# A change to a kernel

A Trainium2 kernel in Tile for eight cores. Each change is traced through the code before it is run; then its result is given, and at the end why.

## The inputs

From the reference program:

~~~python
kernel_name = 'mk_prb_d1_jaxref_r8_792660'
~~~

The reference program's inputs, by name, type and shape, before any split over the cores:

~~~text
L0_attn_resid: bfloat16 [4, 1024, 256]
L0_attn_norm_w: bfloat16 [256]
L0_attn_skip_w: bfloat16 [512, 256]
L0_attn_in_w: bfloat16 [512, 256]
L0_attn_conv_w: bfloat16 [512, 4]
L0_attn_conv_b: bfloat16 [512]
L0_attn_wd1: bfloat16 [128, 512]
L0_attn_wd2: bfloat16 [512, 128]
L0_attn_wd2_b: bfloat16 [512]
L0_attn_wB: bfloat16 [16, 512]
L0_attn_wC: bfloat16 [16, 512]
L0_attn_A_log: bfloat16 [512, 16]
L0_attn_W_D: bfloat16 [512]
L0_attn_out_w: bfloat16 [256, 512]
L0_ffn_Wr: bfloat16 [256, 8]
L0_ffn_W1: bfloat16 [8, 256, 512]
L0_ffn_V1: bfloat16 [8, 256, 512]
L0_ffn_W2: bfloat16 [8, 512, 256]
~~~

## The kernel

This version passes the check below.

~~~python
import concourse.bass as bass
import concourse.tile as tile
from concourse import mybir
from concourse.libnrt import PhysicalAddress, get_dma_mask_from_physical, logical_to_physical_core_id
F32 = mybir.dt.float32
BF16 = mybir.dt.bfloat16
U32 = mybir.dt.uint32
I32 = mybir.dt.int32
ACT = mybir.ActivationFunctionType
ALU = mybir.AluOpType
AX = mybir.AxisListType
ET = mybir.EngineType
L = 1024
D = 256
E = 512
EH = 256
N = 16
NE = 8
FF = 512
EPS = 1e-5
CHUNKS = [(0, 256), (256, 512), (768, 256)]
NCH = len(CHUNKS)
NG = 4
NB = 15
def input_shard_spec():
    return {
        "L0_attn_resid": (("core_a", "core_b"), None, None),
        "L0_attn_skip_w": ("hbm", None),
        "L0_attn_wd2": ("hbm", None),
        "L0_attn_wd2_b": ("hbm",),
        "L0_attn_A_log": ("hbm", None),
        "L0_attn_W_D": ("hbm",),
    }
def kernel(tc, ins, outs):
    from contextlib import ExitStack
    with ExitStack() as st:
        _body(tc, ins, outs, st)
def _body(tc, ins, outs, st):
    nc = tc.nc
    out = outs[0]
    x_in = ins["L0_attn_resid"]
    pid = nc.partition_id()
    j = pid % 2
    def pool(name, bufs=1):
        return st.enter_context(tc.sbuf_pool(name=name, bufs=bufs))
    def psum(name, bufs):
        return st.enter_context(tc.psum_pool(name=name, bufs=bufs))
    cp = pool("const")
    sm = pool("small", 1)
    dap = pool("dap", 8)
    hp = pool("hp", 4)
    hpp = pool("hpp", 4)
    mp = pool("moe", 3)
    slp = pool("slp", 5)
    wep = pool("wep", 4)
    cbp = pool("cbp", 5)
    dgp = pool("dgp", 5)
    dr = st.enter_context(tc.tile_pool(name="dram", bufs=1, space=bass.MemoryType.DRAM))
    ps_mm = psum("psmm", 4)
    ps_b = psum("psb", 2)
    ps_y = psum("psy", 1)
    yrecv = [cp.tile([128, 2, n // 2], BF16, name=f"yrecv{c}") for c, (t0, n) in enumerate(CHUNKS)]
    gath = [dr.tile([8, n // 2, D], BF16, name=f"gath{c}") for c, (t0, n) in enumerate(CHUNKS)]
    ident = cp.tile([128, 128], BF16, name="ident")
    zero = cp.tile([128, 512], BF16, name="zero")
    nc.vector.memset(zero[:], 0.0)
    nc.gpsimd.memset(ident[:], 1.0)
    nc.gpsimd.affine_select(out=ident[:], in_=ident[:], compare_op=ALU.is_equal, fill=0.0,
                            base=0, pattern=[[-1, 128]], channel_multiplier=1)
    for c, (t0, n) in enumerate(CHUNKS):
        nc.gpsimd.dma_start(out=gath[c][:].rearrange("r (i p) d -> p r i d", p=128).rearrange("p r i d -> p (r i) d"),
                            in_=zero[:, 0:D].unsqueeze(1).to_broadcast([128, n // 32, D]))
    cc = st.enter_context(tc.collective(
        replica_groups=[list(range(8))],
        shared_outs=[t[:] for t in yrecv] + [t[:] for t in gath],
        sems=2 * NCH))
    st.enter_context(tc.manual_schedule(engines={ET.PE, ET.Activation, ET.DVE}))
    def ctile(shape, dt, name):
        return cp.tile(shape, dt, name=name)
    dma = nc.sync.dma_start
    adma = nc.scalar.dma_start
    xa = ctile([128, 8, D], BF16, "xa")
    xv = x_in[0].rearrange("(i p) d -> p i d", p=128)
    inw = ctile([128, 4, D], BF16, "inw")
    nw = ctile([128, 2], BF16, "nw")
    cw = ctile([128, 4, 4], BF16, "cw")
    alog = ctile([128, 2, N], BF16, "alog")
    cb = ctile([128, 4], BF16, "cb")
    wd1 = ctile([128, E], BF16, "wd1")
    wbc = ctile([32, E], BF16, "wbc")
    wd2 = ctile([128, 2, 128], BF16, "wd2")
    wd2b = ctile([128, 2], BF16, "wd2b")
    skw = ctile([128, 2, D], BF16, "skw")
    wD = ctile([128, 2], BF16, "wD")
    xo = ctile([128, 4, D], BF16, "xo")
    wr = ctile([128, 2, NE], BF16, "wr")
    outw = ctile([128, 2, E], BF16, "outw")
    dma(out=xa[:, 0:2, :], in_=xv[:, 0:2, :])
    adma(out=inw[:], in_=ins["L0_attn_in_w"].rearrange("(i p) d -> p i d", p=128))
    dma(out=nw[:], in_=ins["L0_attn_norm_w"].rearrange("(k p) -> p k", p=128))
    adma(out=cw[:], in_=ins["L0_attn_conv_w"].rearrange("(i p) k -> p i k", p=128))
    dma(out=xa[:, 2:8, :], in_=xv[:, 2:8, :])
    adma(out=alog[:], in_=ins["L0_attn_A_log"].rearrange("(i p) n -> p i n", p=128))
    dma(out=wd1[:], in_=ins["L0_attn_wd1"][:, :])
    dma(out=wbc[0:16, :], in_=ins["L0_attn_wB"][:, :])
    dma(out=wbc[16:32, :], in_=ins["L0_attn_wC"][:, :])
    dma(out=wd2[:], in_=ins["L0_attn_wd2"].rearrange("(i p) r -> p i r", p=128))
    dma(out=cb[:], in_=ins["L0_attn_conv_b"].rearrange("(i p) -> p i", p=128))
    dma(out=wd2b[:], in_=ins["L0_attn_wd2_b"].rearrange("(i p) -> p i", p=128))
    for c, (t0, n) in enumerate(CHUNKS):
        k = n // 256
        i0 = t0 // 256
        dma(out=xo[:, i0:i0 + k, :],
            in_=x_in[0, bass.ds(j * (n // 2) + t0, n // 2), :].rearrange("(i p) d -> p i d", p=128))
    dma(out=skw[:], in_=ins["L0_attn_skip_w"].rearrange("(i p) d -> p i d", p=128))
    dma(out=wD[:], in_=ins["L0_attn_W_D"].rearrange("(i p) -> p i", p=128))
    dma(out=wr[:], in_=ins["L0_ffn_Wr"].rearrange("(k p) e -> p k e", p=128))
    dma(out=outw[:], in_=ins["L0_attn_out_w"].rearrange("(i p) e -> p i e", p=128))
    irep = ctile([128, 128, NG], BF16, "irep")
    nc.gpsimd.memset(irep[:], 1.0)
    nc.gpsimd.affine_select(out=irep[:], in_=irep[:], compare_op=ALU.is_equal, fill=0.0,
                            base=0, pattern=[[-1, 128], [0, NG]], channel_multiplier=1)
    ones = ctile([128, 128], BF16, "ones")
    nc.vector.memset(ones[:], 1.0)
    epsb = ctile([128, 1], F32, "epsb")
    nc.vector.memset(epsb[:], EPS)
    eps2b = ctile([128, 1], F32, "eps2b")
    nc.vector.memset(eps2b[:], EPS * EPS)
    iota8 = ctile([128, 4, 8], F32, "iota8")
    for e in range(8):
        nc.gpsimd.memset(iota8[:, :, e:e + 1], float(e))
    thr = ctile([128, NE, 4], F32, "thr")
    for k in range(4):
        nc.gpsimd.memset(thr[:, :, k:k + 1], 128.0 * k + 0.5)
    iob = ctile([1, NB, NE], F32, "iob")
    for k in range(NB):
        nc.gpsimd.memset(iob[:, k:k + 1, :], k + 0.5)
    tri = ctile([128, 128], BF16, "tri")
    nc.gpsimd.memset(tri[:], 1.0)
    nc.gpsimd.affine_select(out=tri[:], in_=tri[:], compare_op=ALU.is_gt, fill=0.0,
                            base=0, pattern=[[1, 128]], channel_multiplier=-1)
    xs_d = dr.tile([NB * 128, D], BF16, name="xs_d")
    y_d = dr.tile([NB * 128, D], BF16, name="y_d")
    fill = nc.gpsimd.dma_start(out=xs_d[:].rearrange("(b p) d -> p b d", p=128),
                        in_=zero[:, 0:D].unsqueeze(1).to_broadcast([128, NB, D]))
    xin = ctile([128, 4, 3 + L], BF16, "xin")
    nc.gpsimd.memset(xin[:, :, 0:3], 0.0)
    rot = {"k": 0, "seq": [(ps_mm, "mm")] * 4 + [(ps_y, "py1")]}
    def banks(*seq):
        rot["seq"] = list(seq)
    def bank():
        rot["k"] += 1
        return rot["seq"][rot["k"] % len(rot["seq"])]
    def mm512():
        p, tag = bank()
        return p.tile([128, 512], F32, name="mm", tag=tag)
    def mmb():
        p, tag = bank()
        return p.tile([128, 1024], BF16, name="mmb", tag=tag)
    pw = ps_y.tile([128, 512], F32, name="pw", tag="py0")
    def warm(k):
        for _ in range(k):
            nc.tensor.matmul(pw[:], lhsT=zero[:, 0:128], rhs=zero[:], start=True, stop=True)
    warm(9)
    negA = ctile([128, 2, N], F32, "negA")
    def prep_negA():
        nc.scalar.activation(negA[:], alog[:], ACT.Exp)
        nc.vector.tensor_scalar(negA[:], negA[:], -1.0, None, op0=ALU.mult)
    mva = ctile([128, 8, 2], F32, "mva")
    s12 = ctile([128, 8], F32, "s12")
    rnT = ctile([128, 2, L], BF16, "rnT")
    rn = xa
    def stats(mv, xt, i):
        stt = sm.tile([128, nc.vector.BN_STATS_DIM], F32, name=f"bnst{i % 2}")
        nc.vector.bn_stats(stt[:], xt[:, i, :])
        nc.vector.bn_aggr(mv[:, i, :], stt[:])
    def front_stats(b0, b1):
        for i in range(b0, b1):
            stats(mva, xa, i)
    def front_sd(b0, b1):
        nc.scalar.activation(s12[:, b0:b1], mva[:, b0:b1, 1], ACT.Sqrt, bias=eps2b[:], scale=1.0 + EPS)
        nc.vector.reciprocal(s12[:, b0:b1], s12[:, b0:b1])
    def front_rn(b0, b1):
        for i in range(b0, b1):
            nc.vector.tensor_scalar(rn[:, i, :], xa[:, i, :], mva[:, i, 0:1], s12[:, i:i + 1],
                                    op0=ALU.subtract, op1=ALU.mult)
    def front_ln_b(b0, b1):
        pt = mmb()
        w = (b1 - b0) * 128
        for kk in range(2):
            for i in range(b0, b1):
                o = kk * w + (i - b0) * 128
                nc.tensor.transpose(pt[:, o:o + 128], rn[:, i, kk * 128:(kk + 1) * 128], ident[:])
        src = pt[:, 0:2 * w].rearrange("p (k t) -> p k t", k=2)
        if b0 in (0, 2):
            nc.vector.tensor_copy(rnT[:, :, b0 * 128:b1 * 128], src)
        else:
            nc.scalar.copy(rnT[:, :, b0 * 128:b1 * 128], src)
    nwf = ctile([128, 2], F32, "nwf")
    nc.vector.tensor_copy(nwf[:], nw[:])
    cbf = ctile([128, 4], F32, "cbf")
    wd2bf = ctile([128, 2], F32, "wd2bf")
    inwT = ctile([128, 2, E], BF16, "inwT")
    skwT = ctile([128, 2, EH], BF16, "skwT")
    dcw = ctile([128, 4, 4, 128], BF16, "dcw")
    wd1T = ctile([128, 4, 128], BF16, "wd1T")
    wbcT = ctile([128, 4, 32], BF16, "wbcT")
    wd2T = ctile([128, EH], BF16, "wd2T")
    dwD = ctile([128, 2, 128], BF16, "dwD")
    def prep_inw():
        for kk in range(2):
            pt = mmb()
            for i in range(4):
                nc.tensor.transpose(pt[:, i * 128:(i + 1) * 128], inw[:, i, kk * 128:(kk + 1) * 128], ident[:])
            if kk == 0:
                nc.scalar.activation(inwT[:, kk, :], pt[:, 0:512], ACT.Copy, scale=nwf[:, kk:kk + 1])
            else:
                nc.vector.tensor_scalar(inwT[:, kk, :], pt[:, 0:512], nwf[:, kk:kk + 1], None, op0=ALU.mult)
    def prep_dcw():
        for i in range(4):
            nc.gpsimd.affine_select(out=dcw[:, i, :, :], in_=cw[:, i, :].unsqueeze(2).to_broadcast([128, 4, 128]),
                                    compare_op=ALU.is_equal, fill=0.0, base=0, pattern=[[0, 4], [-1, 128]], channel_multiplier=1)
    def prep_wd():
        nc.vector.tensor_copy(cbf[:], cb[:])
        pt = mmb()
        for i in range(4):
            nc.tensor.transpose(pt[:, i * 128:(i + 1) * 128], wd1[:, i * 128:(i + 1) * 128], ident[:])
            nc.tensor.transpose(pt[:, 512 + i * 32:512 + (i + 1) * 32], wbc[:, i * 128:(i + 1) * 128], ident[0:32, 0:32])
        nc.vector.tensor_copy(wd1T[:].rearrange("p i r -> p (i r)"), pt[:, 0:512])
        nc.vector.tensor_copy(wbcT[:].rearrange("p i r -> p (i r)"), pt[:, 512:640])
        pt = mmb()
        for i in range(2):
            nc.tensor.transpose(pt[:, i * 128:(i + 1) * 128], wd2[:, i, :], ident[:])
        nc.vector.tensor_copy(wd2T[:], pt[:, 0:256])
        nc.vector.tensor_copy(wd2bf[:], wd2b[:])
        nc.gpsimd.affine_select(out=dwD[:], in_=wD[:].unsqueeze(2).to_broadcast([128, 2, 128]),
                                compare_op=ALU.is_equal, fill=0.0, base=0, pattern=[[0, 2], [-1, 128]], channel_multiplier=1)
    def prep_skip():
        pt = mmb()
        for kk in range(2):
            for i in range(2):
                nc.tensor.transpose(pt[:, (2 * kk + i) * 128:(2 * kk + i + 1) * 128],
                                    skw[:, i, kk * 128:(kk + 1) * 128], ident[:])
        for kk in range(2):
            nc.vector.tensor_scalar(skwT[:, kk, :], pt[:, kk * 256:256 + kk * 256], nwf[:, kk:kk + 1], None, op0=ALU.mult)
    carry = ctile([128, N, 2], F32, "carry")
    cdram = dr.tile([N, L], BF16, name="cdram")
    ctt = ctile([16, 512], BF16, "ctt")
    class Front:
        pass
    ft = {}
    def ftile(c, shape, dt, name):
        key = (name, c % 2)
        if key not in ft:
            ft[key] = pool(f"ft_{name}{c % 2}")
        return ft[key].tile(shape, dt, name=f"{name}{c % 2}")
    def front_steps(c):
        t0, n = CHUNKS[c]
        nb = n // 128
        fr = Front()
        fr.c = c
        steps = []
        def alloc():
            fr.xc = ftile(c, [128, 4, n], BF16, "xc")
            fr.g = ftile(c, [128, 2, n], BF16, "g")
            fr.r = ftile(c, [128, n], BF16, "r")
            fr.dl = ftile(c, [128, 2, n], F32, "dl")
            fr.ct = ctt[:, 0:n]
            fr.cbc = []
            fr.dg = []
            fr.bn = ftile(c, [128, nb, N], BF16, "bn")
            fr.u = ftile(c, [128, 2, n], BF16, "u")
            fr.uT = ftile(c, [128, nb, EH], BF16, "uT")
        def inproj(i):
            if i == 0:
                alloc()
            p = mm512()
            for kk in range(2):
                nc.tensor.matmul(p[:, 0:n], lhsT=inwT[:, kk, i * 128:(i + 1) * 128], rhs=rnT[:, kk, t0:t0 + n],
                                 start=kk == 0, stop=kk == 1)
            if c == 0 and i % 2 == 0:
                nc.vector.tensor_copy(xin[:, i, 3 + t0:3 + t0 + n], p[:, 0:n])
            else:
                nc.scalar.copy(xin[:, i, 3 + t0:3 + t0 + n], p[:, 0:n])
        def conv(i):
            p = mm512()
            for k in range(4):
                nc.tensor.matmul(p[:, 0:n], lhsT=dcw[:, i, k, :], rhs=xin[:, i, t0 + k:t0 + k + n],
                                 start=k == 0, stop=k == 3)
            nc.scalar.activation(fr.xc[:, i, :], p[:, 0:n], ACT.Silu, bias=cbf[:, i:i + 1])
        def skip(i):
            p = mm512()
            for kk in range(2):
                nc.tensor.matmul(p[:, 0:n], lhsT=skwT[:, kk, i * 128:(i + 1) * 128], rhs=rnT[:, kk, t0:t0 + n],
                                 start=kk == 0, stop=kk == 1)
            nc.scalar.activation(fr.g[:, i, :], p[:, 0:n], ACT.Silu)
        def rproj():
            p = mm512()
            for i in range(4):
                nc.tensor.matmul(p[:, 0:n], lhsT=wd1T[:, i, :], rhs=fr.xc[:, i, :], start=i == 0, stop=i == 3)
            nc.vector.tensor_copy(fr.r[:], p[:, 0:n])
        def cproj():
            p = mm512()
            for i in range(4):
                nc.tensor.matmul(p[0:16, 0:n], lhsT=wbcT[:, i, 16:32], rhs=fr.xc[:, i, :], start=i == 0, stop=i == 3)
            nc.vector.tensor_copy(fr.ct, p[0:16, 0:n])
            dma(out=cdram[:, t0:t0 + n], in_=fr.ct)
            for k in range(N // NG):
                t = cbp.tile([128, NG, n], BF16, name="cbc")
                dma(out=t[:], in_=cdram[k * NG:(k + 1) * NG, t0:t0 + n].unsqueeze(0).to_broadcast([128, NG, n]))
                fr.cbc.append(t)
        def bproj():
            p = mm512()
            for b in range(nb):
                for i in range(4):
                    nc.tensor.matmul(p[:, b * 16:(b + 1) * 16], lhsT=fr.xc[:, i, b * 128:(b + 1) * 128],
                                     rhs=wbcT[:, i, 0:16], start=i == 0, stop=i == 3)
            nc.vector.tensor_copy(fr.bn[:].rearrange("p b n -> p (b n)"), p[:, 0:nb * 16])
        def delta(i):
            p = mm512()
            nc.tensor.matmul(p[:, 0:n], lhsT=wd2T[:, i * 128:(i + 1) * 128], rhs=fr.r[:], start=True, stop=True)
            nc.scalar.activation(fr.dl[:, i, :], p[:, 0:n], ACT.Softplus, bias=wd2bf[:, i:i + 1])
        def umul():
            for i in range(2):
                nc.vector.tensor_mul(fr.u[:, i, :], fr.dl[:, i, :], fr.xc[:, bass.ds(j * 2 + i, 1), :].rearrange("p a t -> p (a t)"))
        def mkdg(k):
            t = dgp.tile([128, nb, 128, NG], BF16, name="dg")
            shp = [128, nb, 128, NG]
            nc.vector.tensor_tensor(t[:], irep[:].unsqueeze(1).to_broadcast(shp),
                                    fr.bn[:, :, k * NG:(k + 1) * NG].unsqueeze(2).to_broadcast(shp), op=ALU.mult)
            fr.dg.append(t)
        def utr():
            pt = mmb()
            for b in range(nb):
                for i in range(2):
                    nc.tensor.transpose(pt[:, b * 256 + i * 128:b * 256 + (i + 1) * 128],
                                        fr.u[:, i, b * 128:(b + 1) * 128], ident[:])
            if c == 0:
                nc.vector.tensor_copy(fr.uT[:].rearrange("p b e -> p (b e)"), pt[:, 0:nb * 256])
            else:
                nc.scalar.copy(fr.uT[:].rearrange("p b e -> p (b e)"), pt[:, 0:nb * 256])
        pre = [lambda i=i: inproj(i) for i in range(4)]
        silu = [lambda i=i: conv(i) for i in range(4)] + [lambda: skip(0), lambda: skip(1)]
        post = [rproj, lambda: delta(0), lambda: delta(1), cproj, bproj, lambda: mkdg(0), umul, utr]
        if c == 0:
            post = [rproj, bproj, lambda: mkdg(0), cproj, lambda: delta(0), lambda: delta(1), umul, utr]
        fr.mkdg = mkdg
        return fr, pre, silu, post
    y2s = [ctile([128, 2, 2, n // 2], BF16, f"y2_{c}") for c, (t0, n) in enumerate(CHUNKS)]
    class Scan:
        def __init__(self, fr, dve_q=()):
            self.fr = fr
            self.dve_q = dve_q
            self.das = {}
            self.next_exp = 0
            self.qs = {}
            self.pbs = {}
            self.acc_done = 0
            self.py = []
        def exps(self, upto):
            n = CHUNKS[self.fr.c][1]
            while self.next_exp <= min(upto, N - 1):
                p = self.next_exp
                for i in range(2):
                    if n == 512 or i == 0:
                        dat = dap.tile([128, 512], F32, name="da")
                    da = dat[:] if n == 512 else dat[:, i * n:(i + 1) * n]
                    nc.scalar.activation(da, self.fr.dl[:, i, :], ACT.Exp, scale=negA[:, i, p:p + 1])
                    self.das[p, i] = da
                self.next_exp += 1
        def dbx(self, k):
            if k in self.pbs or k >= 2 * N:
                return
            fr = self.fr
            n = CHUNKS[fr.c][1]
            p = k // 2
            pb = ps_b.tile([128, 512], F32, name="pb")
            for o, kk in ((0, k),) if n == 512 else ((0, 2 * p), (n, 2 * p + 1)):
                i = kk % 2
                for b in range(n // 128):
                    nc.tensor.matmul(pb[:, o + b * 128:o + (b + 1) * 128], lhsT=fr.uT[:, b, i * 128:(i + 1) * 128],
                                     rhs=fr.dg[p // NG][:, b, :, p % NG], start=True, stop=True)
                self.pbs[kk] = pb[:, o:o + n]
        def scan(self, k):
            fr = self.fr
            c = fr.c
            n = CHUNKS[c][1]
            p, i = k // 2, k % 2
            if i == 0:
                self.h = hpp.tile([128, 2, n], BF16, name="h")
            da = self.das.pop((p, i))
            nc.vector.tensor_tensor_scan(self.h[:, i, :], da, self.pbs[k],
                                         0.0 if c == 0 else carry[:, p, i:i + 1], ALU.mult, ALU.add)
            if i == 1:
                if p % NG == 1 and p // NG + 1 < N // NG:
                    fr.mkdg(p // NG + 1)
                h = self.h
                q = hp.tile([128, 2, n], BF16, name="q")
                eng = nc.vector if p in self.dve_q else nc.gpsimd
                eng.tensor_tensor(q[:], h[:], fr.cbc[p // NG][:, p % NG:p % NG + 1, :].to_broadcast([128, 2, n]), op=ALU.mult)
                if c < NCH - 1:
                    nc.gpsimd.tensor_copy(carry[:, p, :], h[:, :, n - 1])
                self.qs[p] = q
        def accum(self, upto):
            fr = self.fr
            n = CHUNKS[fr.c][1]
            xo_ = [fr.xc[:, bass.ds(j * 2 + i, 1), :].rearrange("p a t -> p (a t)") for i in range(2)]
            while self.acc_done <= min(upto, N - 1):
                p = self.acc_done
                last = p == N - 1
                if p == 0:
                    if n == 512:
                        ys = [ps_y.tile([128, 512], F32, name="py", tag=f"py{i}") for i in range(2)]
                        self.py = [y[:] for y in ys]
                        for i in range(2):
                            nc.tensor.matmul(self.py[i], lhsT=dwD[:, i, :], rhs=xo_[i], start=True, stop=False)
                    else:
                        y = ps_y.tile([128, 512], F32, name="py", tag="py0")
                        self.py = [y[:, 0:n], y[:, n:2 * n], y[:]]
                        nc.tensor.matmul(y[:], lhsT=zero[:, 0:128], rhs=zero[:], start=True, stop=False)
                        for i in range(2):
                            nc.tensor.matmul(self.py[i], lhsT=dwD[:, i, :], rhs=xo_[i], start=False, stop=False)
                q = self.qs.pop(p)
                if n == 512:
                    for i in range(2):
                        nc.tensor.matmul(self.py[i], lhsT=ident[:], rhs=q[:, i, :], start=False, stop=last)
                else:
                    nc.tensor.matmul(self.py[2], lhsT=ident[:], rhs=q[:].rearrange("p i t -> p (i t)"), start=False, stop=last)
                if last:
                    for i in range(2):
                        nc.vector.tensor_tensor(y2s[fr.c][:, :, i, :], self.py[i].rearrange("p (h t) -> p h t", h=2),
                                                fr.g[:, i, :].rearrange("p (h t) -> p h t", h=2), op=ALU.mult)
                self.acc_done += 1
    res = ctile([128, 4, D], F32, "res")
    wts = ctile([128, 2, 4], F32, "wts")
    posu = ctile([128, 4, 2], I32, "posu")
    blk = ctile([1, NB], I32, "blk")
    xn = ctile([128, 4, D], BF16, "xn")
    mvo = ctile([128, 4, 2], F32, "mvo")
    s1o = ctile([128, 4], F32, "s1o")
    onesf = ctile([128, NE], F32, "onesf")
    nc.gpsimd.memset(onesf[:], 1.0)
    def moe_ln():
        for o, k, n in ((0, 1, 1), (2, 2, 2), (6, 1, 1)):
            d = {0: 0, 2: 1, 6: 3}[o]
            nc.vector.tensor_copy(mvo[:, d:d + n, :], mva[:, bass.ds(j * k + o, n), :])
        nc.scalar.activation(s1o[:], mvo[:, :, 1], ACT.Sqrt, bias=epsb[:])
        nc.vector.reciprocal(s1o[:], s1o[:])
    xrT = inw[:].rearrange("p (k i) d -> p k (i d)", k=2)
    lg = ctile([128, 4, NE], F32, "lg")
    ex = ctile([128, 4, NE], F32, "ex")
    scattered = []
    def after(a, b):
        tc.add_manual_dep(a.ins, b.ins.name, mybir.DependencyInfo(mybir.DependencyClass.Sync, mybir.DependencyReason.DATA),
                          reason="rows written at run-time places")
    def moe_units():
        mv, s1 = mvo, s1o
        bc = [128, 4, NE]
        t_ = {k: sm.tile([128, 4, NE], F32, name=k) for k in ("lgt", "ng", "m8", "idf", "ka", "kb", "ta", "tb", "pos")}
        idx = sm.tile([128, 4, 8], U32, name="idx")
        s_ = {k: sm.tile([128, 4], F32, name=k) for k in ("a1", "b1", "mx", "sums")}
        hot = sm.tile([128, 4, NE], BF16, name="hot")
        pr = sm.tile([128, 5, NE], F32, name="pr")
        gt = sm.tile([128, NE, 4], F32, name="gt")
        nbl = sm.tile([128, NE], F32, name="nbl")
        bend = sm.tile([128, NE], F32, name="bend")
        bst = sm.tile([128, NE], F32, name="bst")
        posf = sm.tile([128, 4, 2], F32, name="posf")
        ge = sm.tile([1, NB, NE], F32, name="ge")
        blf = sm.tile([1, NB], F32, name="blf")
        pc = sm.tile([128, 5, NE], F32, name="pc")
        v = nc.vector
        def tr(dst, src, eng):
            pt = mmb()
            for kk in range(2):
                for i in range(4):
                    nc.tensor.transpose(pt[:, kk * 512 + i * 128:kk * 512 + (i + 1) * 128],
                                        src[:, i, kk * 128:(kk + 1) * 128], ident[:])
            eng(dst, pt[:].rearrange("p (k t) -> p k t", k=2))
        def u_xn():
            for i in range(4):
                nc.gpsimd.tensor_scalar(xn[:, i, :], xo[:, i, :], mv[:, i, 0:1], s1[:, i:i + 1],
                                        op0=ALU.subtract, op1=ALU.mult)
        def u_res():
            v.tensor_scalar(s_["a1"][:], s1[:], 1.0, None, op0=ALU.add)
            v.tensor_mul(s_["b1"][:], mv[:, :, 0], s1[:])
            v.tensor_scalar(s_["b1"][:], s_["b1"][:], -1.0, None, op0=ALU.mult)
            for i in range(4):
                nc.gpsimd.tensor_scalar(res[:, i, :], xo[:, i, :], s_["a1"][:, i:i + 1], s_["b1"][:, i:i + 1],
                                        op0=ALU.mult, op1=ALU.add)
        def u_logits():
            p = mm512()
            for kk in range(2):
                nc.tensor.matmul(p[:, 32:40], lhsT=ones[:], rhs=wr[:, kk, :], start=kk == 0, stop=kk == 1)
            for i in range(4):
                for kk in range(2):
                    nc.tensor.matmul(p[:, i * 8:(i + 1) * 8], lhsT=xrT[:, kk, i * 128:(i + 1) * 128], rhs=wr[:, kk, :],
                                     start=kk == 0, stop=kk == 1)
            v.tensor_copy(pc[:].rearrange("p a e -> p (a e)"), p[:, 0:40])
        def maxes():
            for i in range(4):
                v.max(t_["m8"][:, i, :], t_["ng"][:, i, :])
        def idxs():
            for i in range(4):
                v.max_index(idx[:, i, :], t_["m8"][:, i, :], t_["ng"][:, i, :])
        def onehots():
            v.tensor_tensor(t_["ka"][:], iota8[:], t_["idf"][:, :, 0:1].to_broadcast(bc), op=ALU.is_equal)
            v.tensor_tensor(t_["kb"][:], iota8[:], t_["idf"][:, :, 1:2].to_broadcast(bc), op=ALU.is_equal)
        def ranks():
            p = mm512()
            for i in range(5):
                k = min(i, 3) + (i < 4)
                for a in range(k if i < 4 else 4):
                    nc.tensor.matmul(p[:, i * 8:(i + 1) * 8], lhsT=tri[:] if a == i else ones[:], rhs=hot[:, a, :],
                                     start=a == 0, stop=a == (k if i < 4 else 4) - 1)
            v.tensor_copy(pr[:].rearrange("p a e -> p (a e)"), p[:, 0:40])
        def scatter():
            for k in range(2):
                for i in range(4):
                    d = nc.gpsimd.indirect_dma_start(out=xs_d[:], out_offset=bass.IndirectOffsetOnAxis(ap=posu[:, i, k:k + 1], axis=0),
                                                     in_=xn[:, i, :], in_offset=None)
                    for o in scattered:
                        tc.declare_no_dep(d.ins, o.ins, reason="different rows")
                    after(d, fill)
                    scattered.append(d)
        return [
            u_xn, lambda: tr(xrT, xo, v.tensor_copy), u_logits, u_res,
            lambda: v.tensor_tensor(t_["lgt"][:], pc[:, 4:5, :].to_broadcast(bc), mv[:, :, 0:1].to_broadcast(bc), op=ALU.mult),
            lambda: v.tensor_sub(t_["lgt"][:], pc[:, 0:4, :], t_["lgt"][:]),
            lambda: v.tensor_tensor(lg[:], t_["lgt"][:], s1[:].unsqueeze(2).to_broadcast(bc), op=ALU.mult),
            lambda: v.reduce_max(s_["mx"][:], lg[:], axis=AX.X),
            lambda: v.tensor_sub(lg[:], lg[:], s_["mx"][:].unsqueeze(2).to_broadcast(bc)),
            lambda: nc.scalar.activation(ex[:], lg[:], ACT.Exp),
            lambda: v.tensor_scalar(t_["ng"][:], ex[:], -1.0, None, op0=ALU.mult),
            maxes, idxs,
            lambda: v.tensor_copy(t_["idf"][:], idx[:]),
            onehots,
            lambda: v.tensor_add(hot[:], t_["ka"][:], t_["kb"][:]),
            ranks,
            lambda: v.tensor_tensor(gt[:], pr[:, 4, :].unsqueeze(2).to_broadcast([128, NE, 4]), thr[:], op=ALU.is_gt),
            lambda: v.reduce_sum(nbl[:], gt[:], axis=AX.X),
            lambda: v.tensor_tensor_scan(bend[:], onesf[:], nbl[:], 0.0, ALU.mult, ALU.add),
            lambda: v.tensor_sub(bst[:], bend[:], nbl[:]),
            lambda: v.scalar_tensor_tensor(t_["pos"][:], bst[:].unsqueeze(1).to_broadcast(bc), 128.0, pr[:, 0:4, :],
                                           op0=ALU.mult, op1=ALU.add),
            lambda: v.tensor_mul(t_["ta"][:], t_["ka"][:], t_["pos"][:]),
            lambda: v.tensor_mul(t_["tb"][:], t_["kb"][:], t_["pos"][:]),
            lambda: v.reduce_sum(posf[:, :, 0], t_["ta"][:], axis=AX.X),
            lambda: v.reduce_sum(posf[:, :, 1], t_["tb"][:], axis=AX.X),
            lambda: (v.tensor_copy(posu[:], posf[:]), scatter()),
            lambda: v.tensor_tensor(ge[:], iob[:], bend[0:1, :].unsqueeze(1).to_broadcast([1, NB, NE]), op=ALU.is_gt),
            lambda: v.reduce_sum(blf[:], ge[:], axis=AX.X),
            lambda: v.tensor_scalar(blk[:], blf[:], float(NE - 1), None, op0=ALU.min),
            lambda: v.tensor_mul(t_["ta"][:], t_["ka"][:], ex[:]),
            lambda: v.tensor_mul(t_["tb"][:], t_["kb"][:], ex[:]),
            lambda: v.reduce_sum(wts[:, 0, :], t_["ta"][:], axis=AX.X),
            lambda: v.reduce_sum(wts[:, 1, :], t_["tb"][:], axis=AX.X),
            lambda: v.tensor_add(s_["sums"][:], wts[:, 0, :], wts[:, 1, :]),
            lambda: v.reciprocal(s_["sums"][:], s_["sums"][:]),
            lambda: v.tensor_mul(wts[:], wts[:], s_["sums"][:].unsqueeze(1).to_broadcast([128, 2, 4])),
        ]
    xT = ctile([128, NB, 2, 128], BF16, "xT")
    yg = ctile([128, 4, 2, D], BF16, "yg")
    pd = {}
    def gather_in(g):
        k = min(4, NB - 4 * g)
        xsb = mp.tile([128, 4, D], BF16, name="xsb")
        def load():
            d = dma(out=xsb[:, 0:k, :], in_=xs_d[g * 512:g * 512 + k * 128, :].rearrange("(b p) d -> p b d", p=128))
            for o in scattered:
                after(d, o)
        def tr():
            pt = mmb()
            for b in range(k):
                for kk in range(2):
                    o = b * 256 + kk * 128
                    nc.tensor.transpose(pt[:, o:o + 128], xsb[:, b, kk * 128:(kk + 1) * 128], ident[:])
            nc.scalar.copy(xT[:, 4 * g:4 * g + k, :, :].rearrange("p b k t -> p (b k t)"), pt[:, 0:k * 256])
        return load, tr
    class Block:
        def __init__(self, b):
            self.b = b
            self.k = min(2, NB - (b - b % 2))
        def load_up(self):
            self.e = e = nc.sync.value_load(blk[0:1, self.b:self.b + 1], min_val=0, max_val=NE - 1)
            self.w1 = wep.tile([128, 2, FF], BF16, name="w1")
            dma(out=self.w1[:], in_=ins["L0_ffn_W1"][bass.ds(e, 1)].rearrange("e (k p) f -> p (e k) f", p=128))
        def load_gate(self):
            self.v1 = wep.tile([128, 2, FF], BF16, name="v1")
            dma(out=self.v1[:], in_=ins["L0_ffn_V1"][bass.ds(self.e, 1)].rearrange("e (k p) f -> p (e k) f", p=128))
        def load_down(self):
            self.w2 = wep.tile([128, 4, D], BF16, name="w2")
            dma(out=self.w2[:], in_=ins["L0_ffn_W2"][bass.ds(self.e, 1)].rearrange("e (k p) d -> p (e k) d", p=128))
        def load(self):
            self.load_up()
            self.load_gate()
            self.load_down()
        def ahead(self):
            return B[self.b + 4:self.b + 5]
        def mms(self, w):
            p = mm512()
            for f in range(4):
                for kk in range(2):
                    nc.tensor.matmul(p[:, f * 128:(f + 1) * 128], lhsT=w[:, kk, f * 128:(f + 1) * 128],
                                     rhs=xT[:, self.b, kk, :], start=kk == 0, stop=kk == 1)
            return p
        def up(self):
            p = self.mms(self.w1)
            self.sl = slp.tile([128, 512], BF16, name="sl")
            nc.scalar.activation(self.sl[:], p[:], ACT.Silu)
            for n in self.ahead():
                n.load_up()
        def gate_a(self):
            self.p2 = self.mms(self.v1)
            for n in self.ahead():
                n.load_gate()
        def gate_b(self):
            self.hid = mp.tile([128, 512], BF16, name="hid")
            nc.vector.tensor_tensor(self.hid[:], self.p2[:], self.sl[:], op=ALU.mult)
        def down(self):
            b = self.b
            if b % 2 == 0:
                pd[0] = mm512()
            o = b % 2 * 256
            for f in range(4):
                nc.tensor.matmul(pd[0][:, o:o + D], lhsT=self.hid[:, f * 128:(f + 1) * 128], rhs=self.w2[:, f, :],
                                 start=f == 0, stop=f == 3)
            for n in self.ahead():
                n.load_down()
            if b % 2 == self.k - 1:
                k = self.k
                b0 = b - k + 1
                ysb = mp.tile([128, 2, D], BF16, name="ysb")
                nc.scalar.copy(ysb[:, 0:k, :].rearrange("p b d -> p (b d)"), pd[0][:, 0:k * D])
                dma(out=y_d[b0 * 128:(b + 1) * 128, :].rearrange("(b p) d -> p b d", p=128), in_=ysb[:, 0:k, :])
    def gather_out(i):
        for k in range(2):
            nc.gpsimd.indirect_dma_start(out=yg[:, i, k, :], out_offset=None, in_=y_d[:],
                                         in_offset=bass.IndirectOffsetOnAxis(ap=posu[:, i, k:k + 1], axis=0))
    def combine(i):
        for k in range(2):
            nc.vector.scalar_tensor_tensor(res[:, i, :], yg[:, i, k, :], wts[:, k, i:i + 1], res[:, i, :],
                                           op0=ALU.mult, op1=ALU.add)
    outwT = ctile([128, 4, D], BF16, "outwT")
    def outw_prep():
        pt = mmb()
        for i in range(4):
            for dd in range(2):
                nc.tensor.transpose(pt[:, i * 256 + dd * 128:i * 256 + (dd + 1) * 128],
                                    outw[:, dd, i * 128:(i + 1) * 128], ident[:])
        nc.vector.tensor_copy(outwT[:].rearrange("p i d -> p (i d)"), pt[:])
    fins = [ctile([128, n // 256, D], BF16, f"fin{c}") for c, (t0, n) in enumerate(CHUNKS)]
    def final(c, t):
        t0, n = CHUNKS[c]
        p = mm512()
        for i in range(2):
            nc.tensor.matmul(p[:, 0:D], lhsT=y2s[c][:, bass.ds(j, 1), i, t * 128:(t + 1) * 128].rearrange("p a t -> p (a t)"),
                             rhs=outwT[:, bass.ds(j * 2 + i, 1), :].rearrange("p a d -> p (a d)"), start=i == 0, stop=False)
        for i in range(2):
            nc.tensor.matmul(p[:, 0:D], lhsT=yrecv[c][:, i, t * 128:(t + 1) * 128],
                             rhs=outwT[:, bass.ds(j * -2 + (2 + i), 1), :].rearrange("p a d -> p (a d)"),
                             start=False, stop=i == 1)
        nc.vector.tensor_add(fins[c][:, t, :], p[:, 0:D], res[:, t0 // 256 + t, :])
    def place(arm, r):
        base = arm.logical - arm.logical % 8
        ph = logical_to_physical_core_id(base + r, arm.node_id_4, trn_type="TRN2")
        pa = PhysicalAddress.from_phys(ph)
        return pa.pnc, arm.pa.rid, get_dma_mask_from_physical(int(arm) % 128, ph)
    def exchange_y(c):
        for arm in tc.SwitchCoreId([ET.Pool], n=256):
            me = arm.logical % 8
            pnc, rid, mask = place(arm, me ^ 1)
            cc.remote_dma(yrecv[c][:], y2s[c][:, 1 - me % 2, :, :], remote_sem=cc.sems[c], pid=pnc, routing_id=rid,
                          dma_engine_mask=mask)
    def recv_y(c):
        cc.wait_inc(cc.sems[c], 16, acquire=[yrecv[c][:]])
    def send_final(cs):
        for arm in tc.SwitchCoreId([ET.Pool], n=256):
            me = arm.logical % 8
            pnc, rid, mask = place(arm, 0)
            tot = sum(bin(get_dma_mask_from_physical(
                logical_to_physical_core_id(arm.logical - me + r, arm.node_id_4, trn_type="TRN2"), int(arm) % 128)).count("1")
                for r in range(8))
            for c in cs:
                cc.remote_dma(gath[c][me].rearrange("(i p) d -> p i d", p=128), fins[c][:], remote_sem=cc.sems[NCH + c], pid=pnc, routing_id=rid,
                              dma_engine_mask=mask)
            if me == 0:
                for c in cs:
                    cc.wait_inc(cc.sems[NCH + c], tot, acquire=[gath[c][:]])
        for c in cs:
            t0, n = CHUNKS[c]
            q = n // 128
            dma(out=out[:, t0:t0 + n, :].rearrange("b (p q) d -> b p (q d)", q=q),
                in_=gath[c][:].rearrange("(b r) (p q) d -> b (r p) (q d)", r=2, q=q))
    def emit(steps):
        for s in steps:
            s()
    def run(sc, plan, windows, depth, lag=2):
        at = {}
        for lo, step, units in plan:
            for k, u in enumerate(units):
                at.setdefault(min(int(lo + k * step + 1e-6), 2 * N - 1), []).append(u)
        for s in range(2 * N):
            if not any(a < s < b for a, b in windows):
                sc.exps(s // 2 + depth)
            mine = at.get(s, [])
            first = mine[0] if mine and isinstance(mine[0], tuple) else None
            if first:
                first[0]()
            sc.dbx(s)
            sc.dbx(s + 1)
            sc.scan(s)
            for u in mine:
                if isinstance(u, tuple):
                    if u is not first:
                        u[0]()
                    u[1]()
                else:
                    u()
            if s % 2 == 1:
                sc.accum(s // 2 - lag)
    front_stats(0, 2)
    front_sd(0, 2)
    front_rn(0, 2)
    prep_negA()
    prep_inw()
    warm(2)
    front_stats(2, 4)
    front_ln_b(0, 2)
    prep_dcw()
    fr0, pre, silu, post = front_steps(0)
    fr1, pre1, silu1, post1 = front_steps(1)
    mu = moe_units()
    emit(pre)
    front_stats(4, 8)
    front_sd(2, 8)
    moe_ln()
    prep_wd()
    emit(silu[:4])
    front_rn(2, 6)
    emit(post[:6])
    front_ln_b(2, 4)
    front_ln_b(4, 6)
    emit(pre1[:2])
    prep_skip()
    emit(post[6:])
    sc0 = Scan(fr0)
    sc0.exps(3)
    front_rn(6, 8)
    emit(mu[:2])
    outw_prep()
    B = [Block(b) for b in range(NB)]
    G = [gather_in(g) for g in range(4)]
    def ups(*bs):
        return [B[b].up for b in bs]
    def gates(*bs):
        return [(B[b].gate_a, B[b].gate_b) for b in bs]
    def downs(*bs):
        return [B[b].down for b in bs]
    def loads(*bs):
        return [B[b].load for b in bs]
    sc1 = Scan(fr1)
    run(sc0, [
        (0, 2, pre1[2:]),
        (0, 0.8, mu[2:]),
        (10, 1, silu[4:] + silu1),
        (18, 1, post1[:3]),
        (20, 1, [post1[6], post1[7], post1[4], post1[5], post1[3]]),
        (28, 1, loads(0, 1, 2, 3)),
        (30, 1, [lambda: sc1.exps(1)]),
    ], [(10, 21)], 7)
    fr2, pre2, silu2, post2 = front_steps(2)
    banks((ps_mm, "mm"))
    sc2 = Scan(fr2, (2, 4, 14, 15))
    run(sc1, [
        (0, 1, [G[0][0], G[1][0]]),
        (2, 1, [lambda: sc0.accum(15), lambda: exchange_y(0)]),
        (4, 1, [G[0][1], G[2][0], G[1][1], G[3][0]]),
        (5, 1, ups(0, 1, 2, 3, 4)),
        (7, 1, gates(0, 1, 2, 3, 4)),
        (9, 1, downs(0, 1, 2, 3, 4)),
        (12, 1, [lambda: recv_y(0), lambda: front_ln_b(6, 8)] + pre2),
        (13, 1, [G[2][1]]),
        (14, 1, ups(5, 6, 7, 8, 9)),
        (15, 1, gates(5, 6, 7, 8, 9)),
        (17, 1, downs(5, 6, 7, 8, 9)),
        (21, 1, [G[3][1]]),
        (22, 1, silu2),
        (22, 1, ups(10, 11, 12, 13, 14)),
        (23, 1, gates(10, 11, 12, 13, 14)),
        (25, 1, downs(10, 11, 12, 13, 14)),
        (28, 0.5, post2[:3] + post2[6:] + post2[4:6] + post2[3:4]),
    ], [(5, 10), (14, 19), (22, 28)], 3)
    sc2.exps(1)
    banks((ps_mm, "mm"), (ps_mm, "mm"), (ps_mm, "mm"), (ps_mm, "mm"), (ps_y, "py1"))
    run(sc2, [
        (0, 1, [lambda i=i: gather_out(i) for i in range(4)]),
        (2, 1, [lambda: sc1.accum(15), lambda: exchange_y(1)]),
        (8, 1, [lambda i=i: combine(i) for i in range(4)]),
        (9, 1, [lambda: final(0, 0)]),
        (12, 1, [lambda: recv_y(1)]),
        (13, 1, [lambda: final(1, 0), lambda: final(1, 1), lambda: send_final([0, 1])]),
    ], [], 7)
    sc2.accum(15)
    exchange_y(2)
    recv_y(2)
    final(2, 0)
    send_final([2])
~~~

## The check

Each version is built for the chip and then run in the instruction-level simulator with its race detector on. The run must end, and the outputs must be finite and agree with the reference within bounds. A version can fail by a data race, a semaphore race, a deadlock, NaN or inf, wrong values, a read of memory that it has not written, or a refusal by the build. The simulator fills memory that was never written with NaN and refuses most reads of bytes that still belong to an earlier tile. Tile gives a tile its slot at its first write; tiles of one tag take their slots in the order in which the code first writes them, while other ready work may be reordered; a deadlock over slots is found when the kernel is built. The race detector takes semaphore waits and drains, with what follows from them, as order. Queue order serves between TensorE's matmuls and transposes, except in the row-tile case below; on another engine it does not order a compute instruction's write after an earlier compute instruction's read, whatever the distance. It also counts as data races, when nothing orders them, two engines on one PSUM bank and 32-partition quadrant, reads included; two matmuls from different row tiles of one tiling mode into one bank and quadrant; and two Pool instructions in which different Q7 cores both read or both write the same 16 partitions, the cores being counted from each operand's start partition. A wait on an engine's compute instruction covers its earlier compute instructions. Most reads of SBUF or PSUM bytes last written under another tensor's name are refused, padding included.

## Change 1, to the kernel above

~~~diff
--- before.py
+++ after.py
@@ -56,8 +56,8 @@
     cbp = pool("cbp", 5)
     dgp = pool("dgp", 5)
     dr = st.enter_context(tc.tile_pool(name="dram", bufs=1, space=bass.MemoryType.DRAM))
-    ps_mm = psum("psmm", 4)
-    ps_b = psum("psb", 2)
+    ps_mm = psum("psmm", 3)
+    ps_b = psum("psb", 3)
     ps_y = psum("psy", 1)
     yrecv = [cp.tile([128, 2, n // 2], BF16, name=f"yrecv{c}") for c, (t0, n) in enumerate(CHUNKS)]
     gath = [dr.tile([8, n // 2, D], BF16, name=f"gath{c}") for c, (t0, n) in enumerate(CHUNKS)]
@@ -145,7 +145,7 @@
                         in_=zero[:, 0:D].unsqueeze(1).to_broadcast([128, NB, D]))
     xin = ctile([128, 4, 3 + L], BF16, "xin")
     nc.gpsimd.memset(xin[:, :, 0:3], 0.0)
-    rot = {"k": 0, "seq": [(ps_mm, "mm")] * 4 + [(ps_y, "py1")]}
+    rot = {"k": 0, "seq": [(ps_mm, "mm")] * 3 + [(ps_y, "py1")]}
     def banks(*seq):
         rot["seq"] = list(seq)
     def bank():
@@ -479,7 +479,7 @@
             eng(dst, pt[:].rearrange("p (k t) -> p k t", k=2))
         def u_xn():
             for i in range(4):
-                nc.gpsimd.tensor_scalar(xn[:, i, :], xo[:, i, :], mv[:, i, 0:1], s1[:, i:i + 1],
+                v.tensor_scalar(xn[:, i, :], xo[:, i, :], mv[:, i, 0:1], s1[:, i:i + 1],
                                         op0=ALU.subtract, op1=ALU.mult)
         def u_res():
             v.tensor_scalar(s_["a1"][:], s1[:], 1.0, None, op0=ALU.add)
@@ -514,17 +514,15 @@
                     nc.tensor.matmul(p[:, i * 8:(i + 1) * 8], lhsT=tri[:] if a == i else ones[:], rhs=hot[:, a, :],
                                      start=a == 0, stop=a == (k if i < 4 else 4) - 1)
             v.tensor_copy(pr[:].rearrange("p a e -> p (a e)"), p[:, 0:40])
-        def scatter():
-            for k in range(2):
-                for i in range(4):
-                    d = nc.gpsimd.indirect_dma_start(out=xs_d[:], out_offset=bass.IndirectOffsetOnAxis(ap=posu[:, i, k:k + 1], axis=0),
-                                                     in_=xn[:, i, :], in_offset=None)
-                    for o in scattered:
-                        tc.declare_no_dep(d.ins, o.ins, reason="different rows")
-                    after(d, fill)
-                    scattered.append(d)
+        def scatter(i, k):
+            d = nc.gpsimd.indirect_dma_start(out=xs_d[:], out_offset=bass.IndirectOffsetOnAxis(ap=posu[:, i, k:k + 1], axis=0),
+                                             in_=xn[:, i, :], in_offset=None)
+            for o in scattered:
+                tc.declare_no_dep(d.ins, o.ins, reason="different rows")
+            after(d, fill)
+            scattered.append(d)
         return [
-            u_xn, lambda: tr(xrT, xo, v.tensor_copy), u_logits, u_res,
+            u_xn, lambda: tr(xrT, xo, v.tensor_copy), u_logits,
             lambda: v.tensor_tensor(t_["lgt"][:], pc[:, 4:5, :].to_broadcast(bc), mv[:, :, 0:1].to_broadcast(bc), op=ALU.mult),
             lambda: v.tensor_sub(t_["lgt"][:], pc[:, 0:4, :], t_["lgt"][:]),
             lambda: v.tensor_tensor(lg[:], t_["lgt"][:], s1[:].unsqueeze(2).to_broadcast(bc), op=ALU.mult),
@@ -547,7 +545,7 @@
             lambda: v.tensor_mul(t_["tb"][:], t_["kb"][:], t_["pos"][:]),
             lambda: v.reduce_sum(posf[:, :, 0], t_["ta"][:], axis=AX.X),
             lambda: v.reduce_sum(posf[:, :, 1], t_["tb"][:], axis=AX.X),
-            lambda: (v.tensor_copy(posu[:], posf[:]), scatter()),
+            lambda: v.tensor_copy(posu[:], posf[:]),
             lambda: v.tensor_tensor(ge[:], iob[:], bend[0:1, :].unsqueeze(1).to_broadcast([1, NB, NE]), op=ALU.is_gt),
             lambda: v.reduce_sum(blf[:], ge[:], axis=AX.X),
             lambda: v.tensor_scalar(blk[:], blf[:], float(NE - 1), None, op0=ALU.min),
@@ -558,10 +556,9 @@
             lambda: v.tensor_add(s_["sums"][:], wts[:, 0, :], wts[:, 1, :]),
             lambda: v.reciprocal(s_["sums"][:], s_["sums"][:]),
             lambda: v.tensor_mul(wts[:], wts[:], s_["sums"][:].unsqueeze(1).to_broadcast([128, 2, 4])),
-        ]
+        ], [lambda i=i, k=k: scatter(i, k) for k in range(2) for i in range(4)], u_res
     xT = ctile([128, NB, 2, 128], BF16, "xT")
     yg = ctile([128, 4, 2, D], BF16, "yg")
-    pd = {}
     def gather_in(g):
         k = min(4, NB - 4 * g)
         xsb = mp.tile([128, 4, D], BF16, name="xsb")
@@ -580,7 +577,6 @@
     class Block:
         def __init__(self, b):
             self.b = b
-            self.k = min(2, NB - (b - b % 2))
         def load_up(self):
             self.e = e = nc.sync.value_load(blk[0:1, self.b:self.b + 1], min_val=0, max_val=NE - 1)
             self.w1 = wep.tile([128, 2, FF], BF16, name="w1")
@@ -619,20 +615,15 @@
             nc.vector.tensor_tensor(self.hid[:], self.p2[:], self.sl[:], op=ALU.mult)
         def down(self):
             b = self.b
-            if b % 2 == 0:
-                pd[0] = mm512()
-            o = b % 2 * 256
+            p = mm512()
             for f in range(4):
-                nc.tensor.matmul(pd[0][:, o:o + D], lhsT=self.hid[:, f * 128:(f + 1) * 128], rhs=self.w2[:, f, :],
+                nc.tensor.matmul(p[:, 0:D], lhsT=self.hid[:, f * 128:(f + 1) * 128], rhs=self.w2[:, f, :],
                                  start=f == 0, stop=f == 3)
             for n in self.ahead():
                 n.load_down()
-            if b % 2 == self.k - 1:
-                k = self.k
-                b0 = b - k + 1
-                ysb = mp.tile([128, 2, D], BF16, name="ysb")
-                nc.scalar.copy(ysb[:, 0:k, :].rearrange("p b d -> p (b d)"), pd[0][:, 0:k * D])
-                dma(out=y_d[b0 * 128:(b + 1) * 128, :].rearrange("(b p) d -> p b d", p=128), in_=ysb[:, 0:k, :])
+            ysb = mp.tile([128, D], BF16, name="ysb")
+            nc.scalar.copy(ysb[:], p[:, 0:D])
+            dma(out=y_d[b * 128:(b + 1) * 128, :], in_=ysb[:])
     def gather_out(i):
         for k in range(2):
             nc.gpsimd.indirect_dma_start(out=yg[:, i, k, :], out_offset=None, in_=y_d[:],
@@ -707,8 +698,8 @@
             first = mine[0] if mine and isinstance(mine[0], tuple) else None
             if first:
                 first[0]()
-            sc.dbx(s)
-            sc.dbx(s + 1)
+            for k in range(3):
+                sc.dbx(s + k)
             sc.scan(s)
             for u in mine:
                 if isinstance(u, tuple):
@@ -730,7 +721,7 @@
     prep_dcw()
     fr0, pre, silu, post = front_steps(0)
     fr1, pre1, silu1, post1 = front_steps(1)
-    mu = moe_units()
+    mu, scat, u_res = moe_units()
     emit(pre)
     front_stats(4, 8)
     front_sd(2, 8)
@@ -744,7 +735,7 @@
     emit(pre1[:2])
     prep_skip()
     emit(post[6:])
-    sc0 = Scan(fr0)
+    sc0 = Scan(fr0, (9, 11, 13))
     sc0.exps(3)
     front_rn(6, 8)
     emit(mu[:2])
@@ -760,12 +751,15 @@
     def loads(*bs):
         return [B[b].load for b in bs]
     sc1 = Scan(fr1)
+    NP = len(mu) - 10
     run(sc0, [
         (0, 2, pre1[2:]),
-        (0, 0.8, mu[2:]),
+        (0, 0.75, mu[2:NP]),
         (10, 1, silu[4:] + silu1),
         (18, 1, post1[:3]),
         (20, 1, [post1[6], post1[7], post1[4], post1[5], post1[3]]),
+        (21, 1, scat),
+        (22, 0.8, mu[NP:]),
         (28, 1, loads(0, 1, 2, 3)),
         (30, 1, [lambda: sc1.exps(1)]),
     ], [(10, 21)], 7)
@@ -775,7 +769,7 @@
     run(sc1, [
         (0, 1, [G[0][0], G[1][0]]),
         (2, 1, [lambda: sc0.accum(15), lambda: exchange_y(0)]),
-        (4, 1, [G[0][1], G[2][0], G[1][1], G[3][0]]),
+        (4, 1, [G[0][1], G[2][0], G[1][1], G[3][0], u_res]),
         (5, 1, ups(0, 1, 2, 3, 4)),
         (7, 1, gates(0, 1, 2, 3, 4)),
         (9, 1, downs(0, 1, 2, 3, 4)),
@@ -792,7 +786,7 @@
         (28, 0.5, post2[:3] + post2[6:] + post2[4:6] + post2[3:4]),
     ], [(5, 10), (14, 19), (22, 28)], 3)
     sc2.exps(1)
-    banks((ps_mm, "mm"), (ps_mm, "mm"), (ps_mm, "mm"), (ps_mm, "mm"), (ps_y, "py1"))
+    banks((ps_mm, "mm"), (ps_mm, "mm"), (ps_mm, "mm"), (ps_y, "py1"))
     run(sc2, [
         (0, 1, [lambda i=i: gather_out(i) for i in range(4)]),
         (2, 1, [lambda: sc1.accum(15), lambda: exchange_y(1)]),
~~~

### Trace

1. Hunks in order.
 - `ps_mm` goes from 4 to 3 banks and `ps_b` from 2 to 3. The `rot` sequence becomes three `mm` plus `py1`.
 - `u_xn` moves from Pool to DVE.
 - `scatter` becomes eight units `scatter(i, k)`. `u_res` leaves the list, and `posu` stands alone.
 - `pd` and `Block.k` go. Each `down` takes its own `mm` tile, a `ysb` of [128, 256] and one store of 128 rows.
 - `dbx` looks ahead to `s + 2`.
 - `sc0` gets `dve_q` (9, 11, 13).
 - The `sc0` plan is split at `NP`, with `scat` at step 21 onward. `u_res` joins the `sc1` plan. The late `banks` call loses one `mm`.

2. PSUM space. `mm` has 3 banks, `pb` 3, `py0` 1 and `py1` 1, so 8 of 8 banks per partition are used. The widest tiles, [128, 512] F32 and [128, 1024] BF16, are 2 KiB each. It fits exactly.

3. Can three `mm` slots deadlock PE? PE, ACT and DVE follow code order, so a cycle needs a tile whose last reader is written after the first write of the tile three later in its tag. Most units read their tile before returning. `gate_a` leaves `p2` open until `gate_b`. When the tuple is first, only `dbx` (tag `pb`) and `scan` lie between the halves, and then `u[1]()` comes before any other unit. When it is not first, the halves are adjacent. So one `mm` tile at most is open there. The old `pd[0]` stayed open over two steps, and that holder is gone. Closed by `u[0]()` followed by `u[1]()`.

4. `py1` in the rotation. `sc0` has n = 256, so its accumulation uses `py0` only. Before `sc1`, which holds `py0` and `py1` from step 5 on, `banks((ps_mm, "mm"))` removes `py1`. In the `sc2` run `py1` is back, but the first `mm512` there is `final(0, 0)` at step 9, after `sc1.accum(15)` at step 2. No overlap.

5. `dbx` lookahead with n = 512 (`sc1`). At s = 0 tiles 0, 1, 2 fill the three slots. At s = 1 tile 3 needs the slot of tile 0, last read by `scan(0)`, which is written one step before. At s = 16 tile 18 needs tile 15's slot, read at step 15. At s = 30 `dbx(32)` returns on `k >= 2 * N`. With n = 256 one tile serves both halves of p; at s = 2p tiles p and p + 1 are live.

6. Does lookahead reach a `dg` not yet made? p = 4 means k = 8, first wanted at s = 6. `mkdg(1)` is called in the scan at s = 3. Then k = 16 is wanted at s = 14 and made at s = 11; k = 24 is wanted at 22 and made at 19. `dg` 0 and `uT` come from `post`, before each run. Each list index exists when read.

7. The split of `mu`. After removing `u_res` the list has 36 entries, so `NP` is 26. `mu[2:26]` runs from `u_logits` to the `posu` copy: 24 units at 0.75, the last at int(17.25) = 17. `mu[26:]` is `ge` through the final `wts` product, at steps 22, 22, 23, 24, 25, 26, 26, 27, 28, 29. `blk` is written at 23 and `load_up` first reads it at 28. `ta` and `tb` are rewritten at 24 and 25, after their sums; both sides are on DVE under Tile's tracked dependencies.

8. Scatters. They fall at steps 21 to 28, after `posu` at 17. Each keeps `after(d, fill)` and the no-dep declaration against earlier scatters. Does a gather load see all of them? `G[0][0]` runs at step 0 of `sc1`, when `scattered` holds eight, and `for o in scattered: after(d, o)` gives a Sync edge to each. The Trainium skill on DMA says same-queue DMAs are not ordered and that a completion wait is needed; those edges are that wait.

9. `u_xn` on DVE. BF16 in and out with two F32 [128, 1] scalars, `mvo` and `s1o`, is the form `front_rn` already uses on DVE. Both scalars share a dtype, as the skill's VectorE page requires. `xn` is written once, in `mu[:2]`, well before its scatter reads.

10. `u_res` at `sc1` step 8. It writes `a1` and `b1`, each its own tag in `small`, then `res` on Pool. First reader of `res` is `combine(0)` at `sc2` step 8. `mvo`, `s1o` and `xo` are not rewritten after their first fill. At step 8 `mine[0]` is `u_res`, not a tuple, so `gate(1)` takes the adjacent path.

11. `dve_q` on `sc0`. For p = 9 the `q` slot is that of p = 5. `accum` at s = 15 reads p = 5, and q 9 is written at s = 19, so the release precedes it. At the end q 14 and 15 are open until `sc0.accum(15)` at `sc1` step 2; q 0 of `sc1` at step 1 makes three of four. The `cbc` tiles: `cproj` of `fr1` at step 24 writes four; its fourth takes the slot of `fr0.cbc[2]`, whose last reader is p = 11 at step 23, now on DVE. That reader is still earlier in the code.

12. `down`. Its matmuls write `p[:, 0:D]` with `start=f == 0`, one group per bank. The copy covers exactly 256 columns, all written. Row ranges `b * 128` for b from 0 to 14 cover all 1920 rows of `y_d`. `down(14)` is at step 29 of `sc1`, before `gather_out` at `sc2` step 0. `hid`: in step 9 + b, `gate(b + 2)` precedes `down(b)`, giving three live tiles for `bufs` 3. `ysb` shrinks, so SBUF does not grow.

13. Leftover names. `self.k` and `pd` have no remaining user. `run`'s new loop variable `k` overwrites nothing read later, and `mu, scat, u_res` matches the three returned values.

14. Weighing. No slot has its last reader after its reuse, no read precedes its write, and no removed block carried a wait that is now missing. The riskiest new access is the run of spread-out scatters against the `xs_d` loads, closed by `after(d, o)` over a full list. What remains is unseen scheduling of Pool work between the scatters and the `q` products. The forecast is a pass.

Verdict before the run: it passes the check (chance of passing: 85 in 100).

### Result

The version passed the check.

## Why change 1 passed

A near version read memory that it had not written, or went out of bounds:

~~~text
concourse.bass_interp.WorkerFailure: Worker process crashed during simulation: 1 (exit code 1), 2 (exit code 1), 3 (exit code 1), 4 (exit code 1), 5 (exit code 1), 6 (exit code 1), 7 (exit code 1), 8 (exit code 1)
Worker 1 raised RuntimeError: Attempt to read data for sbuf tensor posu_275 (id: 56) accessed memory that's uninitialized
(The other workers' errors are in this exception's `raised`, and on stderr.)
~~~

From that version to this one:

~~~diff
--- before.py
+++ after.py
@@ -752,12 +752,12 @@
         return [B[b].load for b in bs]
     sc1 = Scan(fr1)
-    NP = len(mu) - 11
+    NP = len(mu) - 10
     run(sc0, [
         (0, 2, pre1[2:]),
-        (0, 0.8, mu[2:NP]),
+        (0, 0.75, mu[2:NP]),
         (10, 1, silu[4:] + silu1),
         (18, 1, post1[:3]),
         (20, 1, [post1[6], post1[7], post1[4], post1[5], post1[3]]),
-        (20, 1, scat),
+        (21, 1, scat),
         (22, 0.8, mu[NP:]),
         (28, 1, loads(0, 1, 2, 3)),
~~~

The change splits `scatter` from `posu`'s write, so the order in which code is emitted now has to put one before the other. `mu` has 36 entries; the `posu` copy is the 26th, index 25. With `NP = len(mu) - 10`, `NP` is 26, so `mu[2:NP]` holds 24 units and ends with `lambda: v.tensor_copy(posu[:], posf[:])`. At 0.75 a step its place is int(17.25), step 17. `(21, 1, scat)` then puts the scatters, whose offsets read `posu`, at steps 21 to 28.

The near version has `NP = len(mu) - 11`, which is 25. `mu[2:NP]` stops at the sum into `posf[:, :, 1]`, and the copy becomes the first unit of `(22, 0.8, mu[NP:])`. Its scatters start at step 20, and at step 22 the `scat` entry is still listed ahead of `mu[NP:]`, so three scatters are emitted before any write of `posu`. The message says `posu_275` was read uninitialized; likely the reader is the first scatter, since the message names no instruction.

The rule comes from the check's text and the message: the simulator refuses most reads of bytes never written. Outside a run-time loop, as here, Tile by itself makes a read wait only for a write that precedes it in the code.

On a chip. No chip run of this version is shown, and a pass in the simulator leaves that open.

The trace in hindsight. The forecast was right. Steps 7 and 8 decided it: 36 entries, `NP` 26, `posu` at 17, scatters from 21; all recount correctly.

Step 3 is false at "stayed open over two steps": in the passing kernel `pd[0]` for blocks 4 and 5 was open from step 13 to step 17, because `downs(5, ...)` starts at 17. Its test, "the tile three later in its tag", names what a cycle needs, not what is enough to make one: seven other `mm` tiles were taken by step 15 while that one was held among four slots, and that kernel passed. Slots come from a free pool.

Step 11's slot names rest on a cyclic guess; its release steps still hold. The pass settles step 14's doubt about Pool scheduling for this version.

To carry over. When a unit list is cut at an index and a consumer is pulled out into its own plan entry, count the list to see on which side the producer falls, then compare the steps and, on a shared step, the order of the plan entries.
